# A change to a kernel

A Trainium2 kernel in raw Bass. Each change is traced through the code before it is run; then its result is given, and at the end why.

## The inputs

From the reference program:

~~~python
kernel_name = 'mk_gnn_resnorm_d1_gnn_r8_5393a1'
~~~

The reference program's inputs, by name, type and shape:

~~~text
x: float32 [6250, 128]
src: int32 [206250]
dst: int32 [206250]
edge_attr_32: float32 [206250, 32]
edge_attr_32_n2: float32 [206250, 32]
edge_weight: float32 [206250]
L0_gnn_rad_W1: float32 [32, 128]
L0_gnn_rad_b1: float32 [128]
L0_gnn_rad_W2: float32 [128, 128]
L0_gnn_rad_b2: float32 [128]
L0_gnn_sph_W1: float32 [32, 128]
L0_gnn_sph_b1: float32 [128]
L0_gnn_sph_W2: float32 [128, 128]
L0_gnn_sph_b2: float32 [128]
L0_gnn_Wq: float32 [128, 128]
L0_gnn_Wk: float32 [128, 128]
L0_gnn_Wv: float32 [128, 128]
~~~

## The kernel

This version passes the check below. Parts that the changes do not touch are left out, as marked.

~~~python
import concourse.bass as bass
from concourse import mybir
from contextlib import ExitStack
D = 128
H = 8
HD = 16
R = 32
G = 512
TG = G // 128
W = 32
NPART = 3
WP = W * NPART
RS, RA = 8, 10
LS, LA = -(-2 * RS // 4) * 4, -(-2 * RA // 4) * 4
def row_tiles(n_groups, rate, lag, taken):
    at, u = [], 0
    while True:
        g = -(-128 * (u + 1) // rate) + lag
        while g in taken:
            g += 1
        if g >= n_groups:
            return at
        at.append(g)
        u += 1
def row_plan(n_groups):
    at_s = row_tiles(n_groups, RS, 1, ())
    at_a = row_tiles(n_groups, RA, 2, at_s)
    return at_s, at_a
NORM_LAG, NORM_GAP = 3, 8
GUESS, NEWTON = float(0x5F3759DF), 11
def norm_plan(n_nodes, n_edges, n_groups):
    at, g = [], 0
    for c in range(n_nodes // 128):
        g = max(-(-(c + 1) * 128 * n_edges // (n_nodes * G)) + NORM_LAG, g + NORM_GAP)
        if g > n_groups - 12 and g != n_groups - 4:
            break
        at.append(g)
    return at
def groups(n_edges):
    ng = -(-n_edges // G)
    return ng + (-ng) % 4
def gnn_program(nc, n_edges, xT, xN, srcT, dstT, dstB, dst0, cutT, rowS, rowA, ef, w1, b1, w2r, w2s, b2r, b2s, wq, wk, wv, cst, lim, out):
# ... lines 43 to 46 left out
    ALU = mybir.AluOpType
    ACT = mybir.ActivationFunctionType
    AX = mybir.AxisListType
    N = xT.shape[1]
    NG = dst0.shape[0]
    T = NG * TG
    NC = -(-N // 128)
    NW = -(-N // W)
    NQ = -(-((NW + 1) * W) // 128) * 128
    NF = N // 128
    TAIL = N - NF * 128
    CUT = TAIL // 16 * 16
    NE = -(-n_edges // G)
    SE = TG * min(16, NG // 2)
    NP = -(-NE // 2)
    NQP = -(-NE // 4)
    assert NQ < 32768 and N >= 128
    KS, ES, DS, QS, HS, MS, OS, WS = 15, 3, 2, 6, 4, 4, 3, 6
    HX = min(7, NE, SE // TG, -(-NC // 4) - 2)
    at_x = [h * (-(-NC // 4) - 3) // max(HX - 1, 1) for h in range(HX)]
    at_s, at_a = row_plan(NE)
    use_s = {g: u for u, g in enumerate(at_s)}
    use_a = {g: u for u, g in enumerate(at_a)}
    KT = TG - 1
    at_n = norm_plan(N, n_edges, NE)
    use_n = {g: c for c, g in enumerate(at_n)}
    NN = len(at_n)
    LC = max(0, NE - 6)
    late = [c for c, g in enumerate(at_n) if g > NE - 12]
    left = list(range(NN, NC))
    NL = len(left)
    batches = [left[i:i + 4] for i in range(0, NL, 4)]
    assert len(batches) <= 8 and len(late) <= 1
    def gathered(g):
        return KT if g in use_s or g in use_a else TG
    kvtab = nc.dram_tensor("kvtab", [NC * 128, 2 * D], f32, kind="Internal").ap()
    qtab = nc.dram_tensor("qtab", [NQ, NPART * D], bf16, kind="Internal").ap()
    dst16 = nc.dram_tensor("dst16", [NG, G], i16, kind="Internal").ap()
    u8 = mybir.dt.uint8
    KVROW, QROW = 4 * 2 * D, 2 * NPART * D
# ... lines 87 to 89 left out
    with ctx:
        def sb(name, shape, dt):
            return ctx.enter_context(nc.sbuf_tensor(name, shape, dt))
        def sem(name):
            return nc.alloc_semaphore(name)
        sp, pool, act, dve, pe = nc.sync, nc.gpsimd, nc.scalar, nc.vector, nc.tensor
        bank = [ctx.enter_context(nc.psum_tensor(f"bank{i}", [128, 512], f32)) for i in range(8)]
        HB = bank[0:4]
        WB = bank[4:6]
        QB = bank[6]
        SB = bank[7]
        accT = sb("accT", [128, NQ], f32)
# ... lines 102 to 113 left out
        fold = cS[:, 4 + W + 256:4 + W + 256 + W]
# ... lines 115 to 124 left out
        rooted = sb("rooted", [128, 1], f32)
        var = sb("var", [128, NC], f32)
        rs = sb("rs", [128, NC], f32)
        step = sb("step", [128, 1], f32)
        sq = sb("sq", [128, max(1, NL), D], f32)
        kvh = sb("kvh", [128, HX * TG, 2 * D], f32)
        rowsS = sb("rowsS", [NG // 4, 2 * LS], i32)
        rowsA = sb("rowsA", [NG // 4, 2 * LA], i32)
        kvS = sb("kvS", [128, 2, 2 * D], f32)
        kvA = sb("kvA", [128, 2, 2 * D], f32)
        kvt = sb("kvt", [128, KS, TG, 2 * D], f32)
        dbt = sb("dbt", [128, DS, 4, G], i16)
        qwt = sb("qwt", [WP, QS, D], bf16)
        ot = sb("ot", [WP, OS, G], bf16)
        t1 = sb("t1", [128, 2, TG, D], f32)
        eft = sb("eft", [128, ES, 2, G], f32)
        warm = sb("warm", [128, 1], f32)
        first = sem("m_first")
        m_kv = [sem(f"m_kv{i}") for i in range(KS)]
        m_ef = [sem(f"m_ef{i}") for i in range(ES)]
        m_db = [sem(f"m_db{i}") for i in range(DS)]
        m_qw = [sem(f"m_qw{i}") for i in range(QS)]
        m_l1, m_si, m_w, m_q, m_ot, m_oh = [
            sem(f"m_{n}") for n in ("l1", "si", "w", "q", "ot", "oh")]
        m_t1, m_t2, m_rd, m_al, m_msg, m_sc, m_acc, m_up = [
            sem(f"m_{n}") for n in ("t1", "t2", "rd", "al", "msg", "sc", "acc", "up")]
        m_part, m_fold = sem("m_part"), sem("m_fold")
        m_cut = sem("m_cut")
# ... lines 153 to 162 left out
        with ExitStack() as pre:
            def psb(name, shape, dt):
                return pre.enter_context(nc.sbuf_tensor(name, shape, dt))
# ... lines 166 to 170 left out
            WA = psb("WA", [D, 3 * D], f32)
            KN, QN = 2 * KS, 5
            qx = psb("qx", [128, QN, 4, NPART, D], bf16)
            def kvs(b, n):
                return kvt[:, b % KN // 2, 2 * (b % 2):2 * (b % 2) + n, :]
            def qs(b):
                return qx[:, b % QN, :, :, :]
            d0f = psb("d0f", [128, NG], f32)
            base = psb("base", [128, NG], f32)
            mm = psb("mm", [128, 10], f32)
            limit = psb("limit", [1, NG], f32)
            room = psb("room", [1, NG], f32)
            b2w = psb("b2w", [3, 4 * D], f32)
            b2t = psb("b2t", [3, 3 * D], bf16)
            zq = psb("zq", [128, NPART * D], bf16)
            xgT = psb("xgT", [128, 2, G], f32)
            s_dst, s_tab, s_wkv, s_wq, s_set, s_eps, s_z, s_d, s_bad, s_badp, s_np, s_win = [
                sem(f"s_{n}") for n in ("dst", "tab", "wkv", "wq", "set", "eps", "z", "d", "bad", "badp",
                                        "np", "win")]
            s_kvp, s_kvc, s_qp, s_q1, s_r0, s_q2, s_q3, s_w1, s_db, s_zo, s_do, s_par, s_dbi, s_cut, s_src, s_src2 = [
                sem(f"s_{n}") for n in ("kvp", "kvc", "qp", "q1", "r0", "q2", "q3", "w1", "db", "zo", "do",
                                        "par", "dbi", "cut", "src", "src2")]
            s_rows, s_bytes = sem("s_rows"), sem("s_bytes")
            s_ef0 = sem("s_ef0")
            s_db0 = sem("s_db0")
            s_xp, s_xc, s_hp, s_ha, s_hd = [sem(f"s_{n}") for n in ("xp", "xc", "hp", "ha", "hd")]
            s_xg = [sem(f"s_xg{i}") for i in range(HX)]
            s_kvo = [sem(f"s_kvo{i}") for i in range(KN)]
            s_qo = [sem(f"s_qo{i}") for i in range(QN)]
            NK = -(-NC // 2)
            NQB = -(-NC // 4)
            XC = 1024
            cuts = [0, 256] + list(range(XC, N, XC))
            s_xt = [sem(f"s_xt{i}") for i in range(len(cuts))]
            def flat(t):
                return t.rearrange("n g -> (n g)").rearrange("(p c) -> p c", p=128)
            sp.dma_start(WA[:, 0:D], wk).then_inc(s_wkv, 16)
            sp.dma_start(WA[:, D:2 * D], wv).then_inc(s_wkv, 16)
            for i, c in enumerate(cuts):
                e = cuts[i + 1] if i + 1 < len(cuts) else N
                sp.dma_start(accT[:, c:e], xT[:, c:e]).then_inc(s_xt[i], 16)
            sp.dma_start(WA[:, 2 * D:3 * D], wq).then_inc(s_wq, 16)
            act.dma_start(srcS[:, 0:SE], srcT[:, 0:SE]).then_inc(s_src, 16)
# ... lines 214 to 220 left out
            act.dma_start(dsti[:, :], dstT).then_inc(s_dst, 16)
            pool.memset(accT[:, N:NQ], 0.0).then_inc(s_set, 1)
            pool.memset(ones[:, :], 1.0).then_inc(s_set, 1)
            pool.memset(ones3[:, :], 1.0).then_inc(s_set, 1)
# ... lines 225 to 233 left out
            def pair(c):
                lo = c // 2 * 2
                return lo * 128, min(2, NC - lo)
            def nodes(c):
                lo, k = pair(c)
                return accT[:, lo:lo + k * 128].rearrange("p (m a) -> p a m", a=k)[:, c % 2, :]
            def xload(c):
                lo, k = pair(c)
                return max(i for i, a in enumerate(cuts) if a <= min(lo + k * 128 - 1, N - 1))
# ... lines 243 to 245 left out
            for c in range(NC):
# ... lines 247 to 256 left out
                if c == NC * 5 // 8:
                    pe.wait_ge(s_bad, 1)
                    pe.matmul(SB[:, 0:1], ones[:, :], mm[:, 4:5], start=True, stop=True).then_inc(s_badp, 1)
            act.wait_ge(s_eps, 1)
            act.activation(warm[:, :], eps[:, :], ACT.Silu)
            for b in range(NK):
# ... lines 263 to 266 left out
                act.activation(kvs(b, n), HB[b % 3][:, 0:n * 256].rearrange("p (a f) -> p a f", a=n),
                               ACT.Copy).then_inc(s_kvc, 1)
            dch = [0]
            def link(ins):
                dch[0] += 1
                ins.then_inc(s_d, 1)
                dve.wait_ge(s_d, dch[0])
            def grouped(t):
                return t.rearrange("p (g t) -> p g t", t=TG)
            def spread(t):
                return t[:, :].rearrange("p (g a) -> p g a", a=1).broadcast_to([128, NG, TG])
# ... lines 278 to 308 left out
            link(dve.tensor_scalar(base[:, :], d0f[:, :], mm[:, 5:6], None, ALU.mult))
            dve.tensor_tensor(grouped(rel[:, :]), grouped(dsti[:, :]), spread(base), ALU.subtract).then_inc(s_win, 1)
            dve.tensor_scalar(basep[:, :], base[0:WP, :], pidx, None, ALU.add).then_inc(s_win, 1)
            dve.tensor_copy(basei[:, :], base[0:1, :]).then_inc(s_win, 1)
            dve.tensor_scalar(baseq[:, :], base[0:1, :], float(QROW), None, ALU.mult).then_inc(s_win, 1)
            nkv, nqo = [0] * KN, [0] * QN
            for b in range(NK):
# ... lines 316 to 320 left out
            for eng in (sp, pool, act, pe, dve):
                eng.wait_ge(s_np, 1)
            passes = nc.values_load(npass[0:1, 0:1], min_val=1, max_val=NW + 1)
            assert NQP > 4
            def features(q, signal):
                sp.dma_start(eft[:, q % ES, :, :], ef[2 * q:2 * q + 2, :, :].rearrange("a p g -> p a g")
                             ).then_inc(signal, 16)
            def destinations(b, signal):
                sp.dma_start(dbt[0:WP, b % DS, :, :].rearrange("p a g -> p (a g)"),
                             dst16[4 * b:4 * b + 4, :].rearrange("(o a) g -> o (a g)", o=1)
                             .broadcast_to([WP, 4 * G])).then_inc(signal, 16)
            def features_landed(q):
                return 16 * sum(i % ES == q % ES for i in range(1, q + 1))
            def destinations_landed(b):
                return 16 * sum(i % DS == b % DS for i in range(1, b + 1))
            XB = [HB[3], QB]
            PB = [(HB[0], HB[1]), (HB[2], SB)]
            def turn(h):
                pe.wait_ge(s_xg[h], 16 * TG)
                if h >= 2:
                    pe.wait_ge(s_xc, h - 1)
                for t in range(TG):
                    m = pe.matmul(XB[h % 2][:, t * 128:(t + 1) * 128], kvh[:, h * TG + t, 0:D], eye,
                                  start=True, stop=True)
                m.then_inc(s_xp, 1)
            def project(h):
                pe.wait_ge(s_xc, h + 1)
                if h >= 2:
                    pe.wait_ge(s_ha, h - 1)
                    pe.wait_ge(s_hd, h - 1)
                for t in range(TG):
                    m = pe.matmul(PB[h % 2][t // 2][:, (t % 2) * 256:(t % 2 + 1) * 256],
                                  xgT[:, h % 2, t * 128:(t + 1) * 128], WA[:, 0:2 * D], start=True, stop=True)
                    if t % 2 == 1:
                        m.then_inc(s_hp, 1)
            pe.wait_ge(s_wq, 16)
            pe.wait_ge(s_par, n_par)
            pe.wait_ge(s_kvc, NK)
            for c in range(NC):
                b, j = c // 4, c % 4
                if j == 0 and b >= 2:
                    pe.wait_ge(s_r0, b - 1)
                m = pe.matmul(WB[b % 2][:, j * 128:(j + 1) * 128], nodes(c),
                              WA[:, 2 * D:3 * D], start=True, stop=True)
                if j == 3 or c == NC - 1:
                    m.then_inc(s_qp, 1)
                    if b - 2 in at_x:
                        project(at_x.index(b - 2))
                    if b in at_x:
                        turn(at_x.index(b))
            def qpart(b, i):
                return qs(b)[:, 0:min(4, NC - 4 * b), i, :]
            def qleft(t, b):
                return t[:, b % 2, 0:min(4, NC - 4 * b), :]
            def qfull(b):
                n = min(4, NC - 4 * b)
                return WB[b % 2][:, 0:n * D].rearrange("p (a f) -> p a f", a=n)
            for b in range(NQB + 1):
                if b - 1 in at_x:
                    h = at_x.index(b - 1)
                    act.wait_ge(s_xp, h + 1)
                    if h >= 2:
                        act.wait_ge(s_hp, 2 * (h - 1))
                    act.activation(xgT[:, h % 2, :], XB[h % 2][:, :], ACT.Copy).then_inc(s_xc, 1)
                if b < NQB:
                    act.wait_ge(s_qp, b + 1)
                    if b >= QN:
                        act.wait_ge(s_qo[b % QN], 16 * (b // QN))
                    act.activation(qpart(b, 0), qfull(b), ACT.Copy).then_inc(s_q1, 1)
                if b >= 1:
                    act.wait_ge(s_r0, b)
                    act.activation(qpart(b - 1, 1), qleft(t1, b - 1), ACT.Copy).then_inc(s_q2, 1)
                if b == NQB // 2:
                    for i in range(KN):
                        act.wait_ge(s_kvo[i], nkv[i])
                if b - 3 in at_x:
                    h = at_x.index(b - 3)
                    act.wait_ge(s_hp, 2 * h + 1)
                    act.activation(kvh[:, h * TG:h * TG + 2, :], PB[h % 2][0][:, :].rearrange("p (a f) -> p a f", a=2),
                                   ACT.Copy).then_inc(s_ha, 1)
            for b in range(NQB + 1):
                if b < NQB:
                    dve.wait_ge(s_q1, b + 1)
                    if b >= 2:
                        dve.wait_ge(s_q3, b - 1)
                    dve.tensor_tensor(qleft(t1, b), qfull(b), qpart(b, 0), ALU.subtract).then_inc(s_r0, 1)
                if b >= 1:
                    dve.wait_ge(s_q2, b)
                    dve.tensor_tensor(qpart(b - 1, 2), qleft(t1, b - 1), qpart(b - 1, 1),
                                      ALU.subtract).then_inc(s_q3, 1)
                if b - 3 in at_x:
                    h = at_x.index(b - 3)
                    dve.wait_ge(s_hp, 2 * h + 2)
                    dve.tensor_copy(kvh[:, h * TG + 2:h * TG + 4, :],
                                    PB[h % 2][1][:, :].rearrange("p (a f) -> p a f", a=2)).then_inc(s_hd, 1)
                if b == min(2, NQB):
                    dve.wait_ge(s_dbi, 16)
                    dve.tensor_copy(db16[:, :], dbi[:, :]).then_inc(s_db, 1)
# ... lines 419 to 426 left out
            for b in range(NQB):
# ... lines 428 to 442 left out
                if b == min(7, NQB - 1):
                    sp.wait_ge(s_win, 4)
                    sp.wait_ge(s_do, 16)
                    destinations(0, s_db0)
                    features(0, s_ef0)
                if b == min(9, NQB - 1):
                    for i in range(KN):
                        sp.wait_ge(s_kvo[i], nkv[i])
            dve.wait_ge(s_win, 4)
            act.dma_start(srcS[:, SE:T], srcT[:, SE:T]).then_inc(s_src2, 16)
            act.wait_ge(s_db, 1)
            dve.wait_ge(s_rows, 32)
            for rows in (rowsS, rowsA):
                dve.tensor_scalar(rows[:, :], rows[:, :], float(KVROW), None, ALU.mult).then_inc(s_bytes, 1)
            dve.wait_ge(s_cut, 16)
            for eng in (act, dve):
                eng.wait_ge(s_zo, 16 * len(range(NC * 128, NQ, 128)))
                for i in range(QN):
                    eng.wait_ge(s_qo[i], nqo[i])
            act.wait_ge(s_win, 4)
            act.wait_ge(s_q3, NQB)
            for i in range(KN):
                pool.wait_ge(s_kvo[i], nkv[i])
            act.wait_ge(s_hp, 2 * HX)
            sp.wait_ge(s_bytes, 2)
            act.wait_ge(s_bytes, 2)
            dve.wait_ge(s_ha, HX)
            dve.wait_ge(s_hd, HX)
            pe.wait_ge(s_ha, HX)
            pe.wait_ge(s_hd, HX)
            pe.wait_ge(s_xc, HX)
            sp.wait_ge(s_win, 4)
            pe.wait_ge(s_w1, 4)
            pe.wait_ge(s_par, n_par)
            dve.wait_ge(s_set, 3)
        oh = sb("oh", [128, WS, TG, W], f32)
        part = sb("part", [128, 2, D], f32)
        partn = sb("partn", [128, 2, 2 * D], f32)
        hs = sb("hs", [128, HS, 2, G], f32)
        t2 = sb("t2", [128, TG, D], f32)
        msg = sb("msg", [128, MS, TG, D], f32)
# ... lines 484 to 487 left out
        with nc.Fori(0, passes):
            def start_of(reg, last):
                return bass.RuntimeValue.of_register_unchecked(reg, min_val=0, max_val=last)
            def kv_row(reg):
                return kv_bytes[bass.ds(start_of(reg, (N - 1) * KVROW), KVROW)].rearrange("(o f) -> o f", o=1)
            def sp_rows(g):
                if g % 2 == 0:
                    sp.load(sp_row, rowsS[g // 4:g // 4 + 1, g % 4 // 2 * LS:(g % 4 // 2 + 1) * LS])
                for r in range(RS * g, RS * (g + 1)):
                    u, p = r // 128, r % 128
                    if u < len(at_s):
                        if p == 0 and u >= 2:
                            sp.wait_ge(m_msg, at_s[u - 2] + 1)
                        sp.dma_start(kvS[p:p + 1, u % 2, :].bitcast(u8), kv_row(sp_row[r % (2 * RS)])
                                     ).then_inc(m_kvS[u % 2], 16)
            def query_rows(g):
                if g >= QS:
                    sp.wait_ge(m_q, g - QS + 1)
                if g % 4 == 0:
                    sp.load(sp_base, baseq[0:1, g:g + 4])
                at = start_of(sp_base[g % 4], (NQ - W) * QROW)
                sp.dma_start(qwt[:, g % QS, :].bitcast(u8),
                             q_bytes[bass.ds(at, W * QROW)].rearrange("(n f) -> n f", n=W * NPART)
                             ).then_inc(m_qw[g % QS], 16)
            def store(c):
                sp.wait_ge(m_y, c + 1)
                sp.dma_start(out[c * 128:(c + 1) * 128, :], partn[:, c % 2, D:2 * D]).then_inc(m_out[c % 2], 16)
            def rows(b):
                return sq[:, 4 * b:4 * b + len(batches[b]), :]
            def columns(b):
                return slice(batches[b][0], batches[b][-1] + 1)
            for i in range(QN):
                sp.wait_ge(s_qo[i], nqo[i])
            sp.wait_ge(s_zo, 16 * len(range(NC * 128, NQ, 128)))
            query_rows(0)
            features(1, m_ef[1])
            for g in range(NE):
                if g + 1 < NE:
                    query_rows(g + 1)
                b, q = g // 4 + 1, g // 4 + 2
                if b < NQP and (g == 0 or g % 4 == 2 and b >= 2):
                    if b >= DS:
                        sp.wait_ge(m_ot, 4 * (b - DS + 1))
                    destinations(b, m_db[b % DS])
                if g % 4 == 3 and q < NQP:
                    if q >= ES:
                        sp.wait_ge(m_l1, 8 * (q - ES + 1))
                    features(q, m_ef[q % ES])
                sp_rows(g)
                if g - 17 in use_n:
                    store(use_n[g - 17])
            q, b = max(range(0, NQP, ES)), max(range(0, NQP, DS))
            sp.wait_ge(m_l1, min(8 * (q + 1), 2 * NE))
            features(0, m_ef[0])
            sp.wait_ge(m_ot, min(4 * (b + 1), NE))
            destinations(0, m_db[0])
            for g in range(NE, NE + 17):
                if g - 17 in use_n:
                    store(use_n[g - 17])
            sp.wait_ge(m_ef[0], features_landed(q) + 16)
            sp.wait_ge(m_db[0], destinations_landed(b) + 16)
            n_out = 0
            for b, cs in enumerate(batches):
                sp.wait_ge(f_y, b + 1)
                whole = [c for c in cs if c < NF]
                if whole:
                    sp.dma_start(out[whole[0] * 128:(whole[-1] + 1) * 128, :].rearrange("(c p) f -> p c f", p=128),
                                 rows(b)[:, 0:len(whole), :]).then_inc(f_out, 16)
                    n_out += 16
                if len(whole) < len(cs) and TAIL > CUT:
                    sp.dma_start(out[NF * 128 + CUT:N, :], rows(b)[CUT:TAIL, len(whole), :]).then_inc(f_out, 16)
                    n_out += 16
            for i in range(2):
                sp.wait_ge(m_out[i], 16 * len(range(i, NN, 2)))
            for g in range(HX, NE):
                if g == SE // TG:
                    pool.wait_ge(s_src2, 16)
                if g >= HX + KS:
                    pool.wait_ge(m_msg, g - KS + 1)
                for t in range(gathered(g)):
                    pool.indirect_dma_start(
                        kvt[:, (g - HX) % KS, t, :], None, kvtab,
                        bass.IndirectOffsetOnAxis(ap=srcS[:, g * TG + t:g * TG + t + 1], axis=0),
                    ).then_inc(m_kv[(g - HX) % KS], 16)
            def l1(p):
                q = p // 2
                if q == 0:
                    pe.wait_ge(s_ef0, 16)
                else:
                    pe.wait_ge(m_ef[q % ES], features_landed(q))
                for i in range(2 * min(2, NE - 2 * p)):
                    if p >= 1:
                        pe.wait_ge(m_si, 4 * (p - 1) + i + 1)
                    pe.matmul(HB[i][:, :], W1[32 * i:32 * i + 32, :], eft[32 * i:32 * i + 32, q % ES, p % 2, :],
                              start=True, stop=True).then_inc(m_l1, 1)
            def gq(g):
                if g == 0:
                    pe.wait_ge(s_q3, NQB)
                    pe.wait_ge(s_tab, 48)
                if g >= 1:
                    pe.wait_ge(m_t2, g)
                pe.wait_ge(m_qw[g % QS], 16 * (g // QS + 1))
                pe.wait_ge(m_ot, g + 1)
                for t in range(TG):
                    m = pe.matmul(QB[:, t * D:(t + 1) * D], ot[:, g % OS, t * 128:(t + 1) * 128],
                                  qwt[:, g % QS, :], start=True, stop=True)
                m.then_inc(m_q, 1)
            def l2(g):
                pe.wait_ge(m_si, 2 * g + 2)
                if g >= 2:
                    pe.wait_ge(m_msg, g - 1)
                for j, w2 in ((0, W2r), (1, W2s)):
                    for t in range(TG):
                        pe.matmul(WB[g % 2][:, t * D:(t + 1) * D], hs[:, g % HS, j, t * 128:(t + 1) * 128],
                                  w2[:, :], start=(j == 0 and t == 0), stop=False, skip_group_check=True)
                pe.matmul(WB[g % 2][:, :], ones3[:, :], b2p[:, :], start=False, stop=True,
                          skip_group_check=True).then_inc(m_w, 1)
            def strips(g):
                return HB[NE - 1 - g] if g >= NE - 3 else SB
            def scat(g):
                pe.wait_ge(m_msg, g + 1)
                if g >= NE - 3:
                    pe.wait_ge(m_si, 2 * NE)
                elif g >= 1:
                    pe.wait_ge(m_acc, g)
                for t in range(TG):
                    m = pe.matmul(strips(g)[32 * t:32 * t + W, 0:D], oh[:, g % WS, t, :], msg[:, g % MS, t, :],
                                  start=True, stop=True)
                if g in use_n:
                    c = use_n[g]
                    m = pe.matmul(strips(g)[:, D:2 * D], accT[:, c * 128:(c + 1) * 128], centre,
                                  start=True, stop=True)
                m.then_inc(m_sc, 1)
            def scat_whole(g):
                pe.wait_ge(m_half, 1)
                for t in range(TG):
                    if t == TG // 2:
                        pe.wait_ge(m_msg, g + 1)
                    m = pe.matmul(strips(g)[:, 2 * D:2 * D + W], msg[:, g % MS, t, :], oh[:, g % WS, t, :],
                                  start=(t == 0), stop=(t == TG - 1))
                m.then_inc(m_sc, 1)
            def parts(g):
                if g in use_n:
                    return partn[:, use_n[g] % 2, 0:D]
                return part[:, g % 2, :]
            def fold_tiles(g):
                pe.wait_ge(m_part, g + 1)
                pe.matmul(strips(g)[:, 2 * D:2 * D + W], parts(g), fold,
                          start=True, stop=True).then_inc(m_fold, 1)
            l1(0)
            for g in range(NE):
                if 3 <= g < NE - 2:
                    scat(g - 3)
                l2(g)
                if g >= NE - 2:
                    scat(g - 3)
                    gq(g)
                if g >= 3:
                    fold_tiles(g - 3)
                if g < NE - 2:
                    gq(g)
                if g % 2 == 0 and g // 2 + 1 < NP:
                    l1(g // 2 + 1)
            scat(NE - 3)
            scat(NE - 2)
            fold_tiles(NE - 3)
            fold_tiles(NE - 2)
            scat_whole(NE - 1)
            pe.wait_ge(m_acc, NE)
            for b, cs in enumerate(batches):
                for j, c in enumerate(cs):
                    m = pe.matmul(bank[b][:, j * D:(j + 1) * D], accT[:, c * 128:(c + 1) * 128], centre,
                                  start=True, stop=True)
                m.then_inc(f_t, 1)
            def silu(g):
                if g == 0:
                    act.wait_ge(s_tab, 48)
                if g >= HS:
                    act.wait_ge(m_w, g - HS + 1)
                for j in range(2):
                    i = 2 * g + j
                    act.wait_ge(m_l1, i + 1)
                    act.activation(hs[:, g % HS, j, :], HB[i % 4][:, :], ACT.Silu,
                                   bias=B1[:, j:j + 1]).then_inc(m_si, 1)
            def act_rows_upto(g):
                return RA * g
            def act_rows(g):
                if g % 2 == 0:
                    act.load(act_row, rowsA[g // 4:g // 4 + 1, g % 4 // 2 * LA:(g % 4 // 2 + 1) * LA])
                for r in range(act_rows_upto(g), act_rows_upto(g + 1)):
                    u, p = r // 128, r % 128
                    if u < len(at_a):
                        if p == 0 and u >= 2:
                            act.wait_ge(m_msg, at_a[u - 2] + 1)
                        act.dma_start(kvA[p:p + 1, u % 2, :].bitcast(u8), kv_row(act_row[r % (2 * RA)])
                                      ).then_inc(m_kvA[u % 2], 16)
            def square(c):
                g = at_n[c]
                act.wait_ge(m_part, g + 1)
                if c >= 1:
                    act.wait_ge(m_sq, c)
                act.activation(sq[:, 0, :], partn[:, c % 2, D:2 * D], ACT.Square, scale=D ** -0.5,
                               accum_out=ss[:, c:c + 1]).then_inc(m_sq, 1)
            def scale(c):
                act.wait_ge(m_nw, NEWTON * (c + 1))
                scale_by(c)
            def scale_by(c):
                act.activation(partn[:, c % 2, D:2 * D], partn[:, c % 2, D:2 * D], ACT.Copy,
                               scale=rs[:, c:c + 1]).then_inc(m_y, 1)
            def late_collect(g):
                act.wait_ge(m_sc, g + 1)
                if g >= 2:
                    act.wait_ge(m_fold, g - 1)
                if g in use_n:
                    c = use_n[g]
                    if c >= 2:
                        act.wait_ge(m_out[c % 2], 16 * (c // 2))
                    act.activation(partn[:, c % 2, :], strips(g)[:, 0:2 * D], ACT.Copy).then_inc(m_part, 1)
                else:
                    act.activation(part[:, g % 2, :], strips(g)[:, 0:D], ACT.Copy).then_inc(m_part, 1)
            for g in range(NE + 12):
                if g < NE:
                    silu(g)
                if g - 5 in use_n and use_n[g - 5] not in late:
                    square(use_n[g - 5])
                if g - 12 in use_n and use_n[g - 12] not in late:
                    scale(use_n[g - 12])
                if g < NE:
                    act_rows(g)
                if g == min(3, NE - 1):
                    act.dma_start(cutS[:, SE:T], cutT[:, SE:T]).then_inc(m_cut, 16)
                if LC <= g - 4 < NE - 1:
                    late_collect(g - 4)
                if g == NE - 1:
                    act.activation(rooted[:, :], eps[:, :], ACT.Sqrt)
                if g - 5 in use_n and use_n[g - 5] in late:
                    c = use_n[g - 5]
                    square(c)
                    act.wait_ge(m_sq, c + 1)
                    act.activation(var[:, c:c + 1], ss[:, c:c + 1], ACT.Sqrt, bias=eps[:, :]).then_inc(m_sd, 1)
# ... lines 728 to 730 left out
            for b, cs in enumerate(batches):
# ... lines 732 to 737 left out
                act.activation(var[:, columns(b)], ss[:, columns(b)], ACT.Sqrt, bias=eps[:, :],
                               scale=1.0 / D).then_inc(f_sd, 1)
            for b, cs in enumerate(batches):
                if cs[-1] == NF and CUT:
# ... lines 742 to 745 left out
            def window_T(g):
                b = g // 4
                if b == 0:
                    dve.wait_ge(s_db0, 16)
                else:
                    dve.wait_ge(m_db[b % DS], destinations_landed(b))
                if g >= OS:
                    dve.wait_ge(m_q, g - OS + 1)
                dve.tensor_scalar(ot[:, g % OS, :], dbt[0:WP, b % DS, g % 4, :], basep[:, g:g + 1], None,
                                  ALU.is_equal).then_inc(m_ot, 1)
            def window(g):
                if g >= WS:
                    dve.wait_ge(m_sc, g - WS + 1)
                dve.tensor_tensor(oh[:, g % WS, :, :],
                                  iota.rearrange("p (a w) -> p a w", a=1).broadcast_to([128, TG, W]),
                                  rel[:, g * TG:(g + 1) * TG].rearrange("p (t a) -> p t a", a=1)
                                  .broadcast_to([128, TG, W]), ALU.is_equal).then_inc(m_oh, 1)
            def windows_upto(g):
                return min(NE, g + 1 + min(2, max(0, g - (NE - 8) + 1)))
            def collect(g):
                dve.wait_ge(m_sc, g + 1)
                if g >= 2:
                    dve.wait_ge(m_fold, g - 1)
                if g in use_n:
                    c = use_n[g]
                    if c >= 2:
                        dve.wait_ge(m_out[c % 2], 16 * (c // 2))
                    dve.tensor_copy(partn[:, c % 2, :], strips(g)[:, 0:2 * D]).then_inc(m_part, 1)
                else:
                    dve.tensor_copy(part[:, g % 2, :], strips(g)[:, 0:D]).then_inc(m_part, 1)
            def first_guess(c):
                v, r = var[:, c:c + 1], rs[:, c:c + 1]
                dve.wait_ge(m_sq, c + 1)
                dve.tensor_scalar(v, ss[:, c:c + 1], 1e-5, None, ALU.add).then_inc(m_nw, 1)
                dve.wait_ge(m_nw, NEWTON * c + 1)
                dve.tensor_scalar(r.bitcast(i32), v.bitcast(i32), -0.5, GUESS, ALU.mult, ALU.add).then_inc(m_nw, 1)
            def refine(c, i):
                v, r = var[:, c:c + 1], rs[:, c:c + 1]
                n = NEWTON * c + 2 + 3 * i
                dve.wait_ge(m_nw, n)
                dve.tensor_scalar(step[:, :], r, r, v, ALU.mult, ALU.mult).then_inc(m_nw, 1)
                dve.wait_ge(m_nw, n + 1)
                dve.tensor_scalar(step[:, :], step[:, :], -0.5, 1.5, ALU.mult, ALU.add).then_inc(m_nw, 1)
                dve.wait_ge(m_nw, n + 2)
                dve.tensor_scalar(r, r, step[:, :], None, ALU.mult).then_inc(m_nw, 1)
            def accumulate(g):
                if g % 4 == 0:
                    dve.load(dve_base, basei[0:1, g:g + 4])
                at = dve.snap(dve_base[g % 4], min_val=0, max_val=NQ - W)
                dve.wait_ge(m_fold, g + 1)
                if g >= 1:
                    dve.wait_ge(m_acc, g)
                dve.tensor_tensor(accT[:, bass.ds(at, W)], accT[:, bass.ds(at, W)], strips(g)[:, 2 * D:2 * D + W],
                                  ALU.add).then_inc(m_acc, 1)
            def accumulate_whole(g):
                if g % 4 == 0:
                    dve.load(dve_base, basei[0:1, g:g + 4])
                at = dve.snap(dve_base[g % 4], min_val=0, max_val=NQ - W)
                dve.wait_ge(m_acc, g)
                dve.wait_ge(m_sc, g + 1)
                dve.scalar_tensor_tensor(accT[:, bass.ds(at, W)], strips(g)[:, 2 * D:2 * D + W], 1.0 / 64,
                                         accT[:, bass.ds(at, W)], ALU.mult, ALU.add).then_inc(m_acc, 1)
            def tiles(t):
                return t.rearrange("p (t f) -> p t f", t=TG)
            def kv_rows(g):
                if g < HX:
                    return kvh[:, g * TG:(g + 1) * TG, :]
                return kvt[:, (g - HX) % KS, :, :]
            def kv_parts(g):
                rows = kv_rows(g)
                if g in use_s:
                    return (0, KT, rows[:, 0:KT, :]), (KT, TG, kvS[:, use_s[g] % 2:use_s[g] % 2 + 1, :])
                if g in use_a:
                    return (0, KT, rows[:, 0:KT, :]), (KT, TG, kvA[:, use_a[g] % 2:use_a[g] % 2 + 1, :])
                return ((0, TG, rows),)
            def halves(g):
                for a, b, kv in kv_parts(g):
                    for c in range(a, b, TG // 2):
                        e = min(b, c + TG // 2)
                        yield c, e, kv[:, c - a:e - a, :]
            def alpha(g):
                return WB[g % 2][:, 0:TG * H]
            def cut_alpha(g):
                return WB[g % 2][:, TG * H:2 * TG * H]
# ... lines 830 to 832 left out
            for g in range(NE):
                s = g % 2
                if g >= HX:
                    dve.wait_ge(m_kv[(g - HX) % KS], 16 * sum(gathered(i) for i in range(HX + (g - HX) % KS, g + 1, KS)))
                dve.wait_ge(m_w, g + 1)
                if g in use_s:
                    dve.wait_ge(m_kvS[use_s[g] % 2], 16 * 128 * (use_s[g] // 2 + 1))
                if g in use_a:
                    dve.wait_ge(m_kvA[use_a[g] % 2], 16 * 128 * (use_a[g] // 2 + 1))
                for a, b, kv in kv_parts(g):
                    m = dve.tensor_tensor(t1[:, s, a:b, :], tiles(WB[s][:, :])[:, a:b, :], kv[:, :, 0:D], ALU.mult)
                m.then_inc(m_t1, 1)
                if 3 <= g < NE - 2:
                    accumulate(g - 3)
                if g + 2 < NE:
                    window_T(g + 2)
                if g - 5 in use_n:
                    first_guess(use_n[g - 5])
                for i in range(3):
                    if g - 6 - i in use_n:
                        refine(use_n[g - 6 - i], i)
                dve.wait_ge(m_t1, g + 1)
                dve.wait_ge(m_q, g + 1)
                dve.tensor_tensor(t2[:, :, :], tiles(QB[:, :]), t1[:, s, :, :], ALU.mult).then_inc(m_t2, 1)
                dve.wait_ge(m_t2, g + 1)
                dve.tensor_reduce(alpha(g),
                                  t2[:, :, :].rearrange("p t (h d) -> p (t h) d", h=H),
                                  AX.X, ALU.add).then_inc(m_rd, 1)
                for k in range(windows_upto(g - 1) if g else 0, windows_upto(g)):
                    window(k)
                if 0 <= g - 2 < LC:
                    collect(g - 2)
                if g >= NE - 2:
                    accumulate(g - 3)
                if g == SE // TG:
                    dve.wait_ge(m_cut, 16)
                dve.wait_ge(m_rd, g + 1)
                dve.tensor_tensor(cut_alpha(g).rearrange("p (t h) -> p t h", h=H),
                                  alpha(g).rearrange("p (t h) -> p t h", h=H),
                                  cutS[:, g * TG:(g + 1) * TG].rearrange("p (t a) -> p t a", a=1)
                                  .broadcast_to([128, TG, H]), ALU.mult).then_inc(m_al, 1)
                dve.wait_ge(m_al, g + 1)
                for a, b, kv in (halves(g) if g == NE - 1 else kv_parts(g)):
                    m = dve.tensor_tensor(msg[:, g % MS, a:b, :].rearrange("p t (h d) -> p t h d", h=H),
                                          kv[:, :, D:2 * D].rearrange("p t (h d) -> p t h d", h=H),
                                          cut_alpha(g)[:, a * H:b * H].rearrange("p (t h a) -> p t h a", h=H, a=1)
                                          .broadcast_to([128, b - a, H, HD]), ALU.mult)
                    if g == NE - 1 and b == TG // 2:
                        m.then_inc(m_half, 1)
                m.then_inc(m_msg, 1)
            accumulate(NE - 3)
            accumulate(NE - 2)
            for c in late:
                dve.wait_ge(m_sd, 1)
                dve.reciprocal(rs[:, c:c + 1], var[:, c:c + 1]).then_inc(m_rr, 1)
            accumulate_whole(NE - 1)
            dve.wait_ge(m_acc, NE)
            for b, cs in enumerate(batches):
                n = len(cs)
                dve.wait_ge(f_sd, b + 1)
                dve.reciprocal(rs[:, columns(b)], var[:, columns(b)]).then_inc(f_rs, 1)
                dve.wait_ge(f_rs, b + 1)
                dve.tensor_tensor(rows(b), bank[b][:, 0:n * D].rearrange("p (a f) -> p a f", a=n),
                                  rs[:, columns(b)].rearrange("p (c a) -> p c a", a=1).broadcast_to([128, n, D]),
                                  ALU.mult).then_inc(f_y, 1)
            last_start = 4 * ((NE - 1) // 4)
            pool.wait_ge(m_ot, NE)
# ... lines 900 to 903 left out
            pool.wait_ge(m_q, last_start + 1)
            pool.wait_ge(m_acc, last_start + 1)
            pool.tensor_copy(basei[:, :], basep[0:1, :]).then_inc(m_up, 1)
            pool.tensor_scalar(baseq[:, :], basep[0:1, :], float(QROW), None, ALU.mult).then_inc(m_up, 1)
            pool.wait_ge(m_up, 4)
            for i in range(KS):
                pool.wait_ge(m_kv[i], 16 * sum(gathered(g) for g in range(HX + i, NE, KS)))
            pool.dma_reset(range(m_kv[0].num, m_kv[-1].num + 1))
            nc.all_engine_barrier(sems_to_clear=sems)
            sp.wait_ge(f_out, n_out)
            sp.sem_clear(f_out)
def kernel(x, src, dst, edge_attr_32, edge_attr_32_n2, edge_weight, L0_gnn_rad_W1, L0_gnn_rad_b1, L0_gnn_rad_W2,
# ... lines 916 to 922 left out
    def arr(a):
        return np.ascontiguousarray(a)
    def edge_cols(a, mode):
        a = np.pad(arr(a), (0, pad), mode=mode)
        return arr(a.reshape(ng * TG, 128).T)
    def feat(a):
        a = np.pad(arr(a), ((0, pad), (0, 0)))
        return a.reshape(ng, G, R).transpose(0, 2, 1)
# ... lines 931 to 936 left out
    cst[:, 4 + W + 256:] = np.tile(np.eye(W), (128 // W, 1)) / 64.0
    w1 = np.concatenate([arr(L0_gnn_rad_W1), arr(L0_gnn_sph_W1)] * 2, 0)
    dst_pad = np.pad(arr(dst), (0, pad), mode="edge")
    src_tiles = np.pad(arr(src), (0, pad)).reshape(ng, TG, 128)
    def row_table(at, rate):
        flat = np.zeros(ng * rate, src_tiles.dtype)
        flat[:128 * len(at)] = src_tiles[at, TG - 1].reshape(-1)
        pairs = flat.reshape(ng // 2, 2 * rate)
        return np.pad(pairs, ((0, 0), (0, -2 * rate % 4))).reshape(ng // 4, -1)
    def norm_limits(n_nodes, n_edges, ng):
        limit = np.zeros((1, ng), np.float32)
        for c, g in enumerate(norm_plan(n_nodes, n_edges, -(-n_edges // G))):
            limit[0, g:] = 128 * (c + 1)
        return limit
# ... lines 951 to 967 left out
    args = {n: nc.dram_tensor(f"in_{n}", a.shape, mybir.dt.from_np(a.dtype), kind="ExternalInput").ap()
            for n, a in data.items()}
    out = nc.dram_tensor("out_0", (n_nodes, D), mybir.dt.float32, kind="ExternalOutput").ap()
# ... lines 971 to 974 left out
~~~

## The check

Each version is built for the chip and then run in the instruction-level simulator with its race detector on. The run must end, and the outputs must be finite and agree with the reference within bounds. A version can fail by a data race, a semaphore race, a deadlock, NaN or inf, wrong values, a read of memory that it has not written, or a refusal by the build. The simulator fills memory that was never written with NaN and refuses most reads of bytes that still belong to an earlier tile.

## Change 1, to the kernel above

~~~diff
--- before.py
+++ after.py
@@ -61,7 +61,7 @@
     NP = -(-NE // 2)
     NQP = -(-NE // 4)
     assert NQ < 32768 and N >= 128
-    KS, ES, DS, QS, HS, MS, OS, WS = 15, 3, 2, 6, 4, 4, 3, 6
+    KS, ES, DS, QS, HS, MS, OS, WS = 15, 3, 3, 6, 4, 3, 3, 6
     HX = min(7, NE, SE // TG, -(-NC // 4) - 2)
     at_x = [h * (-(-NC // 4) - 3) // max(HX - 1, 1) for h in range(HX)]
     at_s, at_a = row_plan(NE)
@@ -136,7 +136,7 @@
         dbt = sb("dbt", [128, DS, 4, G], i16)
         qwt = sb("qwt", [WP, QS, D], bf16)
         ot = sb("ot", [WP, OS, G], bf16)
-        t1 = sb("t1", [128, 2, TG, D], f32)
+        t1 = sb("t1", [128, TG, D], f32)
         eft = sb("eft", [128, ES, 2, G], f32)
         warm = sb("warm", [128, 1], f32)
         first = sem("m_first")
@@ -183,7 +183,7 @@
             b2w = psb("b2w", [3, 4 * D], f32)
             b2t = psb("b2t", [3, 3 * D], bf16)
             zq = psb("zq", [128, NPART * D], bf16)
-            xgT = psb("xgT", [128, 2, G], f32)
+            xgT = eft[:, 2, :, :]
             s_dst, s_tab, s_wkv, s_wq, s_set, s_eps, s_z, s_d, s_bad, s_badp, s_np, s_win = [
                 sem(f"s_{n}") for n in ("dst", "tab", "wkv", "wq", "set", "eps", "z", "d", "bad", "badp",
                                         "np", "win")]
@@ -370,8 +370,9 @@
                         turn(at_x.index(b))
             def qpart(b, i):
                 return qs(b)[:, 0:min(4, NC - 4 * b), i, :]
-            def qleft(t, b):
-                return t[:, b % 2, 0:min(4, NC - 4 * b), :]
+            qrest = eft[:, 1, :, :].rearrange("p k (a f) -> p k a f", f=D)
+            def qleft(b):
+                return qrest[:, b % 2, 0:min(4, NC - 4 * b), :]
             def qfull(b):
                 n = min(4, NC - 4 * b)
                 return WB[b % 2][:, 0:n * D].rearrange("p (a f) -> p a f", a=n)
@@ -389,7 +390,7 @@
                     act.activation(qpart(b, 0), qfull(b), ACT.Copy).then_inc(s_q1, 1)
                 if b >= 1:
                     act.wait_ge(s_r0, b)
-                    act.activation(qpart(b - 1, 1), qleft(t1, b - 1), ACT.Copy).then_inc(s_q2, 1)
+                    act.activation(qpart(b - 1, 1), qleft(b - 1), ACT.Copy).then_inc(s_q2, 1)
                 if b == NQB // 2:
                     for i in range(KN):
                         act.wait_ge(s_kvo[i], nkv[i])
@@ -398,15 +399,16 @@
                     act.wait_ge(s_hp, 2 * h + 1)
                     act.activation(kvh[:, h * TG:h * TG + 2, :], PB[h % 2][0][:, :].rearrange("p (a f) -> p a f", a=2),
                                    ACT.Copy).then_inc(s_ha, 1)
+            dve.wait_ge(s_win, 4)
             for b in range(NQB + 1):
                 if b < NQB:
                     dve.wait_ge(s_q1, b + 1)
                     if b >= 2:
                         dve.wait_ge(s_q3, b - 1)
-                    dve.tensor_tensor(qleft(t1, b), qfull(b), qpart(b, 0), ALU.subtract).then_inc(s_r0, 1)
+                    dve.tensor_tensor(qleft(b), qfull(b), qpart(b, 0), ALU.subtract).then_inc(s_r0, 1)
                 if b >= 1:
                     dve.wait_ge(s_q2, b)
-                    dve.tensor_tensor(qpart(b - 1, 2), qleft(t1, b - 1), qpart(b - 1, 1),
+                    dve.tensor_tensor(qpart(b - 1, 2), qleft(b - 1), qpart(b - 1, 1),
                                       ALU.subtract).then_inc(s_q3, 1)
                 if b - 3 in at_x:
                     h = at_x.index(b - 3)
@@ -463,7 +465,8 @@
             act.wait_ge(s_q3, NQB)
             for i in range(KN):
                 pool.wait_ge(s_kvo[i], nkv[i])
-            act.wait_ge(s_hp, 2 * HX)
+            for eng in (act, sp):
+                eng.wait_ge(s_hp, 2 * HX)
             sp.wait_ge(s_bytes, 2)
             act.wait_ge(s_bytes, 2)
             dve.wait_ge(s_ha, HX)
@@ -525,7 +528,7 @@
                 if g + 1 < NE:
                     query_rows(g + 1)
                 b, q = g // 4 + 1, g // 4 + 2
-                if b < NQP and (g == 0 or g % 4 == 2 and b >= 2):
+                if g % 4 == 0 and b < NQP:
                     if b >= DS:
                         sp.wait_ge(m_ot, 4 * (b - DS + 1))
                     destinations(b, m_db[b % DS])
@@ -603,13 +606,15 @@
                 pe.matmul(WB[g % 2][:, :], ones3[:, :], b2p[:, :], start=False, stop=True,
                           skip_group_check=True).then_inc(m_w, 1)
             def strips(g):
-                return HB[NE - 1 - g] if g >= NE - 3 else SB
+                if g >= NE - 3:
+                    return HB[NE - 1 - g][:, 0:2 * D]
+                return SB[:, g % 2 * 2 * D:(g % 2 + 1) * 2 * D]
             def scat(g):
                 pe.wait_ge(m_msg, g + 1)
                 if g >= NE - 3:
                     pe.wait_ge(m_si, 2 * NE)
-                elif g >= 1:
-                    pe.wait_ge(m_acc, g)
+                elif g >= 2:
+                    pe.wait_ge(m_acc, g - 1)
                 for t in range(TG):
                     m = pe.matmul(strips(g)[32 * t:32 * t + W, 0:D], oh[:, g % WS, t, :], msg[:, g % MS, t, :],
                                   start=True, stop=True)
@@ -623,7 +628,7 @@
                 for t in range(TG):
                     if t == TG // 2:
                         pe.wait_ge(m_msg, g + 1)
-                    m = pe.matmul(strips(g)[:, 2 * D:2 * D + W], msg[:, g % MS, t, :], oh[:, g % WS, t, :],
+                    m = pe.matmul(strips(g)[:, 0:W], msg[:, g % MS, t, :], oh[:, g % WS, t, :],
                                   start=(t == 0), stop=(t == TG - 1))
                 m.then_inc(m_sc, 1)
             def parts(g):
@@ -632,7 +637,7 @@
                 return part[:, g % 2, :]
             def fold_tiles(g):
                 pe.wait_ge(m_part, g + 1)
-                pe.matmul(strips(g)[:, 2 * D:2 * D + W], parts(g), fold,
+                pe.matmul(strips(g)[:, 0:W], parts(g), fold,
                           start=True, stop=True).then_inc(m_fold, 1)
             l1(0)
             for g in range(NE):
@@ -795,7 +800,7 @@
                 dve.wait_ge(m_fold, g + 1)
                 if g >= 1:
                     dve.wait_ge(m_acc, g)
-                dve.tensor_tensor(accT[:, bass.ds(at, W)], accT[:, bass.ds(at, W)], strips(g)[:, 2 * D:2 * D + W],
+                dve.tensor_tensor(accT[:, bass.ds(at, W)], accT[:, bass.ds(at, W)], strips(g)[:, 0:W],
                                   ALU.add).then_inc(m_acc, 1)
             def accumulate_whole(g):
                 if g % 4 == 0:
@@ -803,7 +808,7 @@
                 at = dve.snap(dve_base[g % 4], min_val=0, max_val=NQ - W)
                 dve.wait_ge(m_acc, g)
                 dve.wait_ge(m_sc, g + 1)
-                dve.scalar_tensor_tensor(accT[:, bass.ds(at, W)], strips(g)[:, 2 * D:2 * D + W], 1.0 / 64,
+                dve.scalar_tensor_tensor(accT[:, bass.ds(at, W)], strips(g)[:, 0:W], 1.0 / 64,
                                          accT[:, bass.ds(at, W)], ALU.mult, ALU.add).then_inc(m_acc, 1)
             def tiles(t):
                 return t.rearrange("p (t f) -> p t f", t=TG)
@@ -840,7 +845,7 @@
                 if g in use_a:
                     dve.wait_ge(m_kvA[use_a[g] % 2], 16 * 128 * (use_a[g] // 2 + 1))
                 for a, b, kv in kv_parts(g):
-                    m = dve.tensor_tensor(t1[:, s, a:b, :], tiles(WB[s][:, :])[:, a:b, :], kv[:, :, 0:D], ALU.mult)
+                    m = dve.tensor_tensor(t1[:, a:b, :], tiles(WB[s][:, :])[:, a:b, :], kv[:, :, 0:D], ALU.mult)
                 m.then_inc(m_t1, 1)
                 if 3 <= g < NE - 2:
                     accumulate(g - 3)
@@ -853,7 +858,7 @@
                         refine(use_n[g - 6 - i], i)
                 dve.wait_ge(m_t1, g + 1)
                 dve.wait_ge(m_q, g + 1)
-                dve.tensor_tensor(t2[:, :, :], tiles(QB[:, :]), t1[:, s, :, :], ALU.mult).then_inc(m_t2, 1)
+                dve.tensor_tensor(t2[:, :, :], tiles(QB[:, :]), t1[:, :, :], ALU.mult).then_inc(m_t2, 1)
                 dve.wait_ge(m_t2, g + 1)
                 dve.tensor_reduce(alpha(g),
                                   t2[:, :, :].rearrange("p t (h d) -> p (t h) d", h=H),
~~~

### Trace

1. Hunks in order.
- Constants: `DS` 2→3 (`dbt`, `m_db`), `MS` 4→3 (`msg`).
- `t1` loses its slot axis.
- `xgT` becomes `eft[:, 2]`.
- `qleft` moves from `t1` to `qrest = eft[:, 1]`; its ACT and DVE uses follow.
- `dve.wait_ge(s_win, 4)` is added before the DVE q loop.
- SP also waits `s_hp >= 2*HX`.
- `destinations(b)` is issued at `g % 4 == 0`.
- `strips(g)` becomes a 256-column half of `SB` chosen by `g % 2`, or the first 256 columns of an `HB` bank; `scat` waits `m_acc >= g - 1` instead of `g`.
- `scat_whole`, `fold_tiles`, `accumulate`, `accumulate_whole` use columns `0:W` of the strip.
- The main DVE loop uses the single `t1`.

2. Shapes of the aliases. `eft[:, 2, :, :]` is [128, 2, 512] f32, as `xgT` was. `eft[:, 1]` rearranged with `f=D` is [128, 2, 4, 128], as the old `t1`. Both are SBUF f32 operands on ACT, DVE and PE, which is legal. ACT writes `xgT` before `project` reads it (`s_xc`), and DVE writes `qleft` before ACT reads it (`s_r0`).

3. Does `features(1, m_ef[1])` overwrite slot 1 while `qrest` is live? SP first runs `sp.wait_ge(s_qo[i], nqo[i])` for all slots. The last readers of `qrest` are ACT's copy (`s_q2`) and DVE's subtract (`s_q3`), and the latter waits on `s_q2`. The q stores behind `s_qo` need part 2, but their waits lie in lines 428 to 442 (partly left out: kernel). `features(0, s_ef0)` in the prologue writes slot 0 only, which neither alias uses.

4. Does `features(2)` overwrite `xgT`? At g=3, q=2 < ES, so no `m_l1` wait. The last readers are the `project` matmuls. The added `sp.wait_ge(s_hp, 2 * HX)` covers them: each `project` increments twice, the second on its last matmul. ACT's writes to `xgT` precede through `s_xc`. Closed by that line.

5. Added `dve.wait_ge(s_win, 4)`. The four increments come from earlier DVE instructions, so the count is reached; no cycle arises.

6. `dbt` with three slots. g=0 loads b=1, g=4 loads b=2, g=8 loads b=3 into slot 0 after `m_ot >= 4*(3-3+1) = 4`, meaning `window_T(0..3)` finished with slot 0. `destinations_landed(3)` = 16 (i=3 only), `destinations_landed(4)` = 32 (i=1, 4), matching the loads. Every b from 1 to NQP−1 is reached, since g = 4(b−1) < NE. `window_T(3)` needs `m_q >= 1`, which needs only `query_rows(0)`, issued earlier. The closing reload uses `max(range(0, NQP, DS))`, the last user of slot 0. This place holds.

7. `msg` with three slots. DVE writes `msg[g % 3]` at the end of iteration g; the previous reader is `scat(g-3)`. In iteration g, `accumulate(g - 3)` waits `m_fold >= g-2`; `fold_tiles(g-3)` waits `m_part >= g-2`; `collect(g-3)` waits `m_sc >= g-2`. For g ≥ NE−2 the `accumulate(g - 3)` still stands before the `msg` write. The slot is free in time.

8. Single `t1`. The write in iteration g+1 follows the read by `t2` of iteration g; `dve.wait_ge(m_t2, g + 1)` stands between them. The read waits `m_t1 >= g+1`. Both directions are ordered.

9. Fold output in `0:W` over the scatter output in `0:D`. `fold_tiles(k)` waits `m_part >= k+1`, so the collect has copied the strip out before it is overwritten. Its operands `parts(g)` and `fold` are in SBUF. `scat_whole(NE-1)` writes `HB[0][:, 0:W]` and never had a scatter into `0:D`; its `start=(t == 0)` group is alone there.

10. Reuse of a half. `scat(k)` writes half k%2, last read by `accumulate(k-2)`; `m_acc >= k-1` covers it. By address the new wait is sufficient. All matmuls into `SB` use `start=True, stop=True`, so clearing written-bits across halves breaks no group.

11. Both halves lie in one bank: `SB = bank[7]` is [128, 512] f32, 2 KiB per partition; even k takes columns 0:256, odd k 256:512. The Trainium skill, "PSUM — Partial Sum Buffer", states that two engines on the same bank and quadrant at once collide even on disjoint columns, and that guards must go by bank, not address. The question: can `scat(k)` run while DVE reads the other half in `accumulate(k-1)`?

12. PE order: iteration g runs `scat(g-3)`, `l2(g)`, `fold_tiles(g-3)`, `gq(g)`. `scat(1)` is in PE iteration 4 and waits only `m_msg >= 2`; with `elif g >= 2` it has no `m_acc` wait, where the old code had `m_acc >= 1`. `accumulate(0)` is in DVE iteration 3, after `t1(3)` and after `m_fold >= 1`, reading `SB[:, 0:32]` on all 128 partitions.

13. Is there an indirect order? PE waits before `scat(1)`: `fold_tiles(0)` needs `m_part >= 1`, from `collect(0)` in DVE iteration 2. `gq(3)` needs `m_t2 >= 3` (iteration 2), `m_ot >= 4` (`window_T(3)`, iteration 1) and a DMA. `l2(3)` needs `m_msg >= 2`. Iteration 3 is odd, so no `l1` follows; `l1(2)` in iteration 2 waits on ACT's `silu`, which depends on PE alone. None reaches DVE iteration 3. In the other direction, `accumulate(0)` waits `m_fold >= 1` only, which precedes `scat(1)` on PE. So PE writes `SB[0:128, 256:384]` over four quadrants with nothing ordering it against the DVE read of `SB[:, 0:32]`.

14. Middle trip. `scat(7)` in PE iteration 10 waits `m_msg >= 8`, `m_acc >= 6`. `accumulate(6)` runs in DVE iteration 9 and makes `m_acc` 7. `gq(9)` waits `m_t2 >= 9`, from DVE iteration 8. The pair is again unordered, on every trip up to k = NE−4. Timing makes overlap plausible: after `fold_tiles(6)`, PE does four `gq` matmuls then `scat(7)`, while DVE does `t1(9)` then `accumulate(6)`.

15. Other `SB` pairs. `collect(k)` against `fold_tiles(k-1)`: the collect waits `m_sc >= k+1`, and `scat(k)` follows `fold_tiles(k-1)` on PE, where matmuls complete in program order. ACT's `late_collect(k)` waits `m_sc >= k+1` and `m_fold >= k-1` only; `scat(k)` no longer implies `accumulate(k-1)`, so ACT and DVE reads of `SB` are also unordered for k from NE−6 to NE−4. That is a second, later bank conflict.

16. Deadlock and space. The `scat` wait is only loosened. SBUF changes per partition: `dbt` +4 KiB, `t1` −2 KiB, `msg` −2 KiB, `xgT` −4 KiB in the prologue; no growth.

17. Weighing. Byte-level ordering holds everywhere traced, and values would be right if only addresses counted. The prologue alias of step 3 rests on unseen lines and is only a possibility. The unordered PE write and DVE read in bank 7 is certain on every schedule and first appears at `scat(1)` against `accumulate(0)`. The forecast is a PSUM bank conflict reported as a data race.

Verdict before the run: it fails with a data race (chance of passing: 10 in 100).

### Result

The version failed with a data race.

~~~text
PsumBankConflict: PSUM bank conflict (core 0): DVE READ(bank7) and the earlier PE WRITE(bank7) both use PSUM bank 7, partitions 0-31, and nothing orders them: the earlier instruction is PE instruction #225 and engine DVE is only synchronized with PE instructions through #220.
Prior Instruction I-10828 :  PE Matmult wait:S[m_msg]>=2 out=[dt.float32@bank7_set+256:[[512, 32], [1, 128]]] in=[dt.float32@msg_set+512:[[1536, 128], [1, 128]], dt.float32@oh_set+128:[[768, 128], [1, 32]]] start_tensor_calc=True stop_tensor_calc=True tile_size=(128, 32) tile_position=(0, 0) 
Current Instruction I-29592 : DVE TensorTensor out=[dt.float32@accT_set:R[DVE_tmp_29595][[6400, 128], [1, 32]]] in=[dt.float32@accT_set:R[DVE_tmp_29595][[6400, 128], [1, 32]], dt.float32@bank7_set:[[512, 128], [1, 32]]] op=AluOpType.add  update:S[m_acc]++1
~~~

## Trying a fix

Steps 12 and 13 found this fault: I-10828 is `scat(1)`, waiting `m_msg` >= 2 and writing bank7 from column 256; I-29592 is `accumulate(0)`, reading bank7 from column 0. The loosened `m_acc` wait omits that neighbouring half; requiring `g` orders the whole bank, including step 15's ACT reads.

~~~diff
--- before.py
+++ after.py
@@ -614,6 +614,6 @@
                 if g >= NE - 3:
                     pe.wait_ge(m_si, 2 * NE)
-                elif g >= 2:
-                    pe.wait_ge(m_acc, g - 1)
+                elif g >= 1:
+                    pe.wait_ge(m_acc, g)
                 for t in range(TG):
                     m = pe.matmul(strips(g)[32 * t:32 * t + W, 0:D], oh[:, g % WS, t, :], msg[:, g % MS, t, :],
~~~

Each `scat(g)` into `SB` now follows `accumulate(g - 1)`, and `late_collect(g)` inherits that order through `m_sc`. No deadlock follows: the DVE reaches that accumulate one iteration before PE needs it, also in the last two iterations. No buffer grows. The single `t1`, three `msg` slots and three `dbt` slots traced as ordered. The remaining risk is the `eft` aliases, which rest partly on left-out prologue lines. Chance of passing: 88 in 100.

The patched version passed the check.

The run confirms that the restored `m_acc` wait clears the conflict; the patched version was not run on a chip. It cures the fault by putting each later `scat` into `SB` behind the previous group's `accumulate`. The forecast's "Each `scat(g)`" starts at `g` = 1, since `scat(0)` has no predecessor. It gives up the overlap of neighbouring strips, so alternating halves buys none. The `eft` aliases still rest partly on left-out lines, and no run tested a hunk alone.

## Why change 1 failed

The deciding rule is in the Trainium skill, "PSUM — Partial Sum Buffer": two engines that access one bank and quadrant at the same time collide even at disjoint columns, so guards go by bank and quadrant. On a chip the two instructions do harm when they overlap in time: the skill reports `PSUM_COLLISION`, status 1004 and mostly wrong data for the reader. Before the change, `elif g >= 1: pe.wait_ge(m_acc, g)` kept `scat` off the bank until the previous `accumulate` had read it.

The trace in hindsight. Steps 11 to 13 decided it, and their pair is the one that the run reported.

Three "only" or "alone" claims are false without affecting the outcome. Step 6, "needs only `query_rows(0)`": `gq(0)` also waits `s_q3 >= NQB`, `s_tab >= 48` and `m_ot >= 1`. Step 13, "depends on PE alone": `silu(0)` also waits `s_tab >= 48`. Step 15, "`m_sc >= k+1` and `m_fold >= k-1` only": for k in `use_n` with c >= 2 it also waits `m_out`.

Step 3 rested on left-out lines. The patched version keeps the `qrest` alias and passed, so the check found no fault there. Step 15's conflict of ACT and DVE reads follows from the code but was not reached by the failing run; the restored wait orders that pair too.

Steps 10 and 17 missed a second use of the old wait. For `g` in `use_n`, `scat(g)` also reads `accT[:, c * 128:(c + 1) * 128]`, and the loosened wait no longer orders that read after the `accT` write of `accumulate(g - 1)`. The limits that `norm_limits` sets for that block start at group `g`, so the printed code does not keep group `g - 1` off those columns. Step 17's claim that values would be right if only addresses counted is therefore not established. The restored wait orders this pair as well.

To carry over. When two of TensorE, VectorE and ScalarE use different columns of one PSUM bank, check that every pair of their accesses that shares a quadrant is ordered, reads against reads included, since the guard must hold per bank and quadrant, not per address. Before a wait is loosened, check also every other buffer that it orders.
